# Attention, two routed expert layers and a state-space scan in one kernel

A Trainium2 kernel in raw Bass, and a series of changes to it. Each change is traced through the code, then its result is given.

The kernel attends over four sequences of 512 tokens and normalises the result. It applies a first expert layer, a state-space block and a second expert layer, and each expert layer adds a shared expert to the top-two routed ones. Every engine runs its own program, and explicit semaphores order them; `layers(name, per_layer)` lets both layers share one semaphore, with layer 1's waits offset by `per_layer`. In `routing()` the Vector engine turns the top-two choices into positions and builds `lane_oh` and `marks` in the `work` buffer. The Tensor engine multiplies them over 32 groups in `table()` to find which token row each lane of each 128-lane slot holds. The Vector engine reads that table back after `table_ps`, and the routed expert steps follow.

## The inputs

The reference program's inputs, by name, type and shape:

~~~text
L0_attn_x: float32 [4, 512, 128]
L0_attn_W_qkv: float32 [384, 128]
L0_attn_W_out: float32 [128, 128]
L0_ffn_shared_w1: float32 [512, 128]
L0_ffn_shared_w2: float32 [128, 512]
L0_ffn_experts_w1: float32 [8, 512, 128]
L0_ffn_experts_w2: float32 [8, 128, 512]
L0_ffn_gate_w: float32 [8, 128]
L1_attn_norm_w: float32 [128]
L1_attn_W_in: float32 [128, 512]
L1_attn_conv_w: float32 [256, 1, 4]
L1_attn_W_x: float32 [256, 96]
L1_attn_W_dt: float32 [64, 256]
L1_attn_b_dt: float32 [256]
L1_attn_A_log: float32 [256, 16]
L1_attn_D_param: float32 [256]
L1_attn_W_out: float32 [256, 128]
L1_ffn_w_router: float32 [128, 8]
L1_ffn_w_gate: float32 [8, 128, 512]
L1_ffn_w_up: float32 [8, 128, 512]
L1_ffn_w_down: float32 [8, 512, 128]
L1_ffn_ws_gate: float32 [128, 512]
L1_ffn_ws_up: float32 [128, 512]
L1_ffn_ws_down: float32 [512, 128]
~~~

## The kernel

This version passes the check below. Parts that the changes do not touch are left out, as marked.

~~~python
import numpy as np
import concourse.bass as bass
from concourse import mybir
from contextlib import ExitStack, contextmanager
F32 = mybir.dt.float32
BF16 = mybir.dt.bfloat16
I32 = mybir.dt.int32
U32 = mybir.dt.uint32
ALU = mybir.AluOpType
ACT = mybir.ActivationFunctionType
AXX = mybir.AxisListType.X
ds = bass.ds
P = 128
D = 128
NB = 4
S = 512
QT = S // P
T = NB * S
NT = T // P
NE = 8
HID = 512
HB = HID // P
ROUTED = (2 * T + NE * (P - 1)) // P
PAIRS = 2 * NT
RING = 8
BACK = 4 * T
EI = 256
EH = EI // P
NS = 16
KC = 4
DTR = 64
BC = 2 * NS
LN_EPS = 1e-5
RMS_EPS = 1e-6
SCALE = float(D) ** -0.5
NEVER = -3.0e38
class Steps:
    def __init__(self, eng, sem):
        self.eng, self.sem, self.n, self.marks = eng, sem, 0, 0
    def mark(self, ins):
        ins.then_inc(self.sem, 1)
        self.n = self.n + 1
        self.marks += 1
    def link(self, ins):
        self.mark(ins)
        self.eng.wait_ge(self.sem, self.n)
    @contextmanager
    def loop(self, lo, hi, per):
        base, before = self.n, self.marks
        with self.eng.Fori(0, hi - lo) as i:
            self.n = base + i * per
            yield i + lo
            assert self.marks - before == per, (self.marks - before, per)
        self.n = base + (hi - lo) * per
class Share:
    def __init__(self, sem, base):
        self.sem, self.base = sem, base
    def at(self, n):
        return self.sem, n + self.base
def build(nc, a, out):
    ctx = ExitStack()
    with ctx:
        def sb(name, shape, dt=F32):
            return ctx.enter_context(nc.sbuf_tensor(name, shape, dt))
        def sem(name):
            return ctx.enter_context(nc.semaphore(name))
        xn_rows = nc.dram_tensor("xn_rows", (T, D), F32).ap()
        y_choice = nc.dram_tensor("y_choice", (2 * T, D), F32).ap()
        bc_rows = nc.dram_tensor("bc_rows", (NB * NS, 2 * S), F32).ap()
# ... lines 70 to 99 left out
        stats_n = sb("stats_n", [P, QT])
        mv = sb("mv", [P, QT, 2])
        rstd = sb("rstd", [P, QT])
        shift = sb("shift", [P, QT])
        half = sb("half", [P, 2, NT])
        eps = sb("eps", [P, 2, NT])
        logits = sb("logits", [P, NT, NE])
        rank8 = sb("rank8", [P, NE]); rank8i = sb("rank8i", [P, NE], I32)
        slot_row = sb("slot_row", [P, ROUTED]); slot_rowi = sb("slot_rowi", [P, ROUTED], I32)
        eq = sb("eq", [P, NT, NE]); sc = sb("sc", [P, NT, NE]); l2 = sb("l2", [P, NT, NE])
        oh = [sb(f"oh{k}", [P, NT, NE]) for k in range(2)]
        mm = [sb(f"mm{k}", [P, NT]) for k in range(2)]
        ms = [sb(f"ms{k}", [P, NT]) for k in range(2)]
        mask = sb("mask", [P, NE, NT])
        gap = sb("gap", [P, NT]); egap = sb("egap", [P, NT]); den = sb("den", [P, NT]); zsum = sb("zsum", [P, NT])
        gates = [sb(f"gates{k}", [P, NT]) for k in range(2)]
        carry = sb("carry", [P, NE, NT])
        incl = sb("incl", [P, NE, NT])
        cnt_i = sb("cnt_i", [P, NE], I32); cnt = sb("cnt", [P, NE]); ends = sb("ends", [P, NE]); offs = sb("offs", [P, NE])
        pos = sb("pos", [P, NT, NE]); posk = sb("posk", [P, NT, NE]); posf = sb("posf", [P, 2, NT])
        posi = sb("posi", [P, PAIRS], I32); lane_i = sb("lane_i", [P, PAIRS], I32); slot_i = sb("slot_i", [P, PAIRS], I32)
        lane = sb("lane", [P, PAIRS], BF16); slot_of = sb("slot_of", [P, PAIRS], BF16)
        counti = sb("counti", [P, P], I32); count_up = sb("count_up", [P, P], BF16)
        group_i = sb("group_i", [P, PAIRS], I32); group_no = sb("group_no", [P, PAIRS], BF16)
        row_i = sb("row_i", [P, 1], I32); row_no = sb("row_no", [P, 1])
        slot_ef = sb("slot_ef", [P, ROUTED])
        held = sb("held", [P, ROUTED]); vacant = sb("vacant", [P, ROUTED])
        held_i = sb("held_i", [P, ROUTED], U32); source = sb("source", [P, ROUTED], U32)
        dest = sb("dest", [P, ROUTED], U32)
        slot_e = sb("slot_e", [P, ROUTED], I32)
        xin = [rows[:, (QT + k) * D:(QT + k + 1) * D] for k in range(4)] + [normed[:, k, :] for k in range(4)]
        xT = [sb(f"xT{k}", [P, P]) for k in range(2)]
        wide = sb("wide", [P, 8 * HID])
        th, ga, hs, hT = ([wide[:, (2 * j + k) * HID:(2 * j + k + 1) * HID] for k in range(2)] for j in range(4))
        yout = [sb(f"yout{k}", [P, D]) for k in range(4)] + [pre[:, k, :] for k in range(4)]
        work = sb("work", [P, 12 * 1024])
        def area(at, *shape):
            n = int(np.prod(shape))
            v = work[:, at:at + n]
            if len(shape) == 2:
                v = v.rearrange("p (a b) -> p a b", a=shape[0])
            return v
        past = area(11792, ROUTED, NE)
        xb = area(0, QT, D)
        xbT = area(512, S)
# ... lines 145 to 148 left out
        mx = area(6656, QT); nmx = area(6660, QT); rs = area(6664, QT); rinv = area(6668, QT)
        lane_oh = area(2048, 2048).bitcast(BF16).rearrange("p (g r) -> p g r", g=PAIRS)
        slot_oh = area(4096, PAIRS * ROUTED // 2).bitcast(BF16).rearrange("p (g s) -> p g s", g=PAIRS)
        marks = area(4736, PAIRS * ROUTED).bitcast(BF16).rearrange("p (g c s) -> p g c s", g=PAIRS, c=2)
        sT = [area(6720 + 2048 * k, HB, S) for k in range(2)]
        base = [wide[:, 0:T], area(0, T)]
# ... lines 155 to 169 left out
        def halves_in(w, at):
            return w[:, at:at + EH * S].rearrange("p (h t) -> p h t", h=EH)
# ... lines 172 to 176 left out
        ps = ctx.enter_context(nc.psum_tensor("ps", [P, 8, 512], F32))
        def bank(k, n=512):
            return ps[:, k, 0:n]
        dbu = ps[:, 1:3, :]
        du = ps[:, 4:6, :]
        LOOSE = (0, 3)
        def tile_of(ap, t):
            return ap[:, ds(t * D, D)]
        def x_tile(t):
            return x_all[:, ds(t * D, D)]
        def x_seq(b):
            return x_all[:, ds(b * QT * D, QT * D)].rearrange("p (q w) -> p q w", w=D)
        def tiles(ap):
            return ap.rearrange("p (q d) -> p q d", d=D)
        def layers(name, per_layer):
            s = sem(name)
            return [Share(s, l * per_layer) for l in range(2)]
        def fetches(k):
            return (ROUTED - k + RING - 1) // RING
        ld_x = sem("ld_x"); ld_gate = sem("ld_gate"); ld_att = sem("ld_att"); ld_f0 = sem("ld_f0"); ld_f1 = sem("ld_f1"); ld_ss = sem("ld_ss")
        consts = sem("consts"); diag_set = sem("diag_set")
        w_ps = sem("w_ps"); w_set = sem("w_set")
        pool_step = sem("pool_step"); dve_step = sem("dve_step"); act_step = sem("act_step")
        xb_loaded = sem("xb_loaded"); xbT_ps = sem("xbT_ps"); xbT_set = sem("xbT_set")
        qm_ps = sem("qm_ps"); qmT_set = sem("qmT_set"); v_ps = sem("v_ps"); v_set = sem("v_set")
        scores_ps = sem("scores_ps"); nmax_set = sem("nmax_set"); probs_set = sem("probs_set")
        pT_ps = sem("pT_ps"); pT_set = sem("pT_set"); ctx_ps = sem("ctx_ps"); ctx_added = sem("ctx_added")
        stats_set = layers("stats_set", NB); rstd_set = layers("rstd_set", NB)
        normed_set = layers("normed_set", NB); kept = layers("kept", NB)
        xs_stored = layers("xs_stored", 16 * NB)
        nT_ps = layers("nT_ps", NB); nT_set = layers("nT_set", NB)
        logit_ps = layers("logit_ps", NB); logits_set = layers("logits_set", NB)
        mask_set = layers("mask_set", 1); count_ps = layers("count_ps", 1)
        counts_taken = layers("counts_taken", 1)
        gap_set = layers("gap_set", 1); egap_set = layers("egap_set", 1)
        onehot_set = layers("onehot_set", 1); table_ps = layers("table_ps", 1)
        expert_set = layers("expert_set", 1); idx_set = layers("idx_set", 1)
        sh_ps = layers("sh_ps", NB * HB); gate_set = layers("gate_set", 0); sT_set = layers("sT_set", NB * HB)
        sy_ps = layers("sy_ps", NB); base_set = layers("base_set", NB)
        xin_loaded_ = [layers(f"xin_loaded{k}", 16 * fetches(k)) for k in range(RING)]
        xin_loaded = [[r[l] for r in xin_loaded_] for l in range(2)]
        x_ps = layers("x_ps", ROUTED); xT_set = layers("xT_set", ROUTED)
        h_ps = layers("h_ps", ROUTED); th_set = layers("th_set", 0)
        hs_set = layers("hs_set", ROUTED); hT_ps = layers("hT_ps", ROUTED)
        hT_set = layers("hT_set", ROUTED); y_ps = layers("y_ps", ROUTED)
        yout_set = layers("yout_set", ROUTED)
        ys_sent_ = [layers(f"ys_sent{k}", 16 * fetches(k)) for k in range(RING)]
        ys_sent = [[r[l] for r in ys_sent_] for l in range(2)]
        gathered_ = [layers(f"gathered{k}", NB // 2 * 32) for k in range(2)]
        gathered = [[r[l] for r in gathered_] for l in range(2)]
        fix_mid = sem("fix_mid")
        var_set = layers("var_set", 2)
        std_set = layers("std_set", 2); layer_out = layers("layer_out", NB)
        out_stored = sem("out_stored")
        taps_ps = sem("taps_ps"); taps_set = sem("taps_set"); bias_set = sem("bias_set"); pull_set = sem("pull_set"); rms_set = sem("rms_set")
        a_set = sem("a_set"); xn_set = sem("xn_set")
        xn_ps = sem("xn_ps"); xnT_set = sem("xnT_set"); z_ps = sem("z_ps")
# ... lines 234 to 244 left out
        def slot_steps(step):
            for i in range(-2, ROUTED + 1):
                step(i)
        before_ps, tiles_ps = (ps[:, 0, P + k * NT * NE:P + (k + 1) * NT * NE] for k in range(2))
        GROUPS = (((0, 1), (1, NB)), tuple((b, b + 1) for b in range(NB)))
        def valid(i, n=ROUTED):
            return 0 <= i < n
        def wait_pos(eng, s, value):
            if value <= 0:
                return
            eng.wait_ge(*s.at(value))
        @block.sync
        def _(sp):
            def load_seq(b):
                if not isinstance(b, int):
                    sp.wait_ge(xbT_ps, b)
                sp.dma_start(xb, a["x"][ds(b * S, S), :].rearrange("(q p) d -> p q d", p=P)).then_inc(xb_loaded, 16)
            def load_weights(done, *pairs):
                for dst, name in pairs:
                    sp.dma_start(dst[:], a[name]).then_inc(done, 16)
# ... lines 265 to 275 left out
            def keep_rows(l, b):
                sp.wait_ge(*normed_set[l].at(b + 1))
                sp.dma_start(xn_rows[ds(b * S, S), :].rearrange("(q p) d -> p q d", p=P),
                             x_seq(b) if l else normed[:, :, :]).then_inc(xs_stored[l].sem, 16)
# ... lines 280 to 295 left out
            def spread_rows(b):
# ... lines 297 to 301 left out
                for j in range(NS):
# ... lines 303 to 305 left out
                    if n >= 4:
                        sp.wait_ge(hc_set, n - 3)
                    sp.dma_start(bc_all[j % 4], bc_rows[n:n + 1, :].to_broadcast([P, 2 * S])).then_inc(bc_loaded[j % 4], 16)
            for b in range(NB):
                spread_rows(b)
# ... lines 311 to 317 left out
        def _(pe):
# ... lines 319 to 335 left out
            def turn_rows(l, b):
                pe.wait_ge(*normed_set[l].at(b + 1))
                for q in range(QT):
                    last = tr(ps[:, 5, q * P:(q + 1) * P], normed[:, q, :], ident[:, :])
                last.then_inc(nT_ps[l].sem, 1)
            def score_rows(l, b):
                pe.wait_ge(*nT_set[l].at(b + 1))
                for q in range(QT):
                    last = mm_(ps[:, 6, q * NE:(q + 1) * NE], nT_all[:, b * S + q * P:b * S + (q + 1) * P], gate[l][:, :],
                               start=True, stop=True)
                last.then_inc(logit_ps[l].sem, 1)
                pe.wait_ge(*logits_set[l].at(b + 1))
            def router(l, b):
                turn_rows(l, b)
                score_rows(l, b)
# ... lines 351 to 405 left out
            pe.wait_ge(ld_gate, 32)
            for b in range(1, NB - 1):
                attend(b, False, False)
            attend(NB - 1, False, True)
            pe.wait_ge(ld_f0, 32)
            shared_up(0, 0, (0, 1, 2))
            turn_rows(0, NB - 1)
            shared_up(0, 0, (3,))
            score_rows(0, NB - 1)
            def moe(l):
                wa, wb, wc = ((w1, None, w2), (wg, wu, wd))[l]
                hbank = (4, 6)
                pe.wait_ge(*((ld_f0, 32), (ld_f1, 48))[l])
                def counts():
                    pe.wait_ge(*mask_set[l].at(1))
                    if l == 0:
                        pe.wait_ge(*sT_set[0].at(HB))
                    flat = mask[:, :, :].rearrange("p e t -> p (e t)")
                    mm_(before_ps, before[:, :], flat, start=True, stop=True)
                    mm_(tiles_ps, ones[:, :], flat, start=True, stop=True).then_inc(count_ps[l].sem, 1)
                def table():
                    pe.wait_ge(*onehot_set[l].at(1))
                    for g in range(PAIRS):
                        last = mm_(ps[:, 1, 0:2 * ROUTED], lane_oh[:, g, :], marks[:, g, :, :].rearrange("p c s -> p (c s)"),
                                   start=(g == 0), stop=(g == PAIRS - 1))
                    last.then_inc(table_ps[l].sem, 1)
                if l == 0:
                    shared_up(l, 1, (0, 1, 2))
                else:
                    shared_up(l, 0, (3,))
                counts()
                shared_up(l, 1, (3,) if l == 0 else range(HB))
                shared_down(l, 0)
                if l == 0:
                    shared_up(l, 2)
                    shared_down(l, 1)
                    table()
                    shared_up(l, 3)
                else:
                    shared_up(l, 2, (0, 1))
                    table()
                    shared_down(l, 1)
                pe.wait_ge(*expert_set[l].at(1))
                pe.wait_ge(*counts_taken[l].at(1))
                pe.wait_ge(*base_set[l].at(2))
# ... lines 451 to 455 left out
                def expert_of(i):
                    if i not in expert:
                        expert[i] = pe.value_load(slot_e[0:1, i:i + 1], min_val=0, max_val=NE * HID)
                    return expert[i]
                def step(i):
# ... lines 461 to 466 left out
                    if valid(h):
# ... lines 468 to 471 left out
                        last = mm_(bank(hbank[0] + p), xT[p][:, :], wa[:, ds(e, HID)], start=True, stop=True)
                        if wb is not None:
                            last = mm_(bank(hbank[1] + p), xT[p][:, :], wb[:, ds(e, HID)], start=True, stop=True)
                        last.then_inc(h_ps[l].sem, 1)
# ... lines 476 to 494 left out
            pe.wait_ge(diag_set, 2 + EH)
            pe.wait_ge(*yout_set[0].at(ROUTED))
            for k in range(2):
                mm_(bank(6 + k), ones[:, :], tap_diag[:, k * 512:(k + 1) * 512], start=True, stop=True)
            mm_(ps[0:DTR + 1, LOOSE[1], 0:EI], ones[:, 0:DTR + 1], bias_diag, start=True, stop=True).then_inc(taps_ps, 1)
            pe.wait_ge(*hT_set[0].at(ROUTED))
            shared_down(0, 2)
            pe.wait_ge(bias_set, 1)
# ... lines 503 to 526 left out
            def project_z(x, h):
                if x > 0:
                    pe.wait_ge(relu_set, x)
                mm_(bank(LOOSE[h] if x > 0 else 6 + h), w_in[:, EI + h * P:EI + (h + 1) * P], xnT[:, KC - 1:KC - 1 + S],
                    start=True, stop=True).then_inc(z_ps, 1)
            def project_low(x):
                pe.wait_ge(xa_set, x * EH + EH)
                for h in range(EH):
                    last = mm_(ps[0:DTR + BC, LOOSE[0], :], w_x[:, h, :], xa[:, h, :], start=(h == 0), stop=(h == EH - 1))
                last.then_inc(low_ps, 1)
            def project_dt(x):
                pe.wait_ge(dts_set, x + 1)
                for h in (1, 0):
                    if h == 0:
                        pe.wait_ge(bc_set, x + 1)
                    last = mm_(bank(LOOSE[h]), w_dt[:, h * P:(h + 1) * P], dts[:, :], start=True, stop=True)
                last.then_inc(dl_ps, 1)
# ... lines 544 to 568 left out
            def add_up(n, j):
                pe.wait_ge(hc_set, n + 1)
                for h in range(EH):
                    last = mm_(bank(6 + h), ident[:, :], hc[j % 4][:, h, :], start=False, stop=(j == NS - 1))
                last.then_inc(y_sum, 1)
# ... lines 574 to 629 left out
        def _(act):
            A = nc.scalar.activation
            steps = Steps(act, act_step)
            def cp(dst, src, **kw):
                return A(dst, src, ACT.Copy, **kw)
            act.wait_ge(w_ps, 1)
            cp(wqk[:, :], bank(5, P)).then_inc(w_set, 1)
            act.wait_ge(w_ps, 2)
            cp(wvo[:, :], bank(6, P)).then_inc(w_set, 1)
            def project(b):
                act.wait_ge(xbT_ps, b + 1)
                cp(xbT, bank(6)).then_inc(xbT_set, 1)
            def values(b):
                act.wait_ge(v_ps, b + 1)
                cp(v_all[:, ds(b * S, S)], bank(6)).then_inc(v_set, 1)
            def router(l, b, k=5):
                act.wait_ge(*nT_ps[l].at(b + 1))
                cp(nT_all[:, b * S:(b + 1) * S], bank(k)).then_inc(nT_set[l].sem, 1)
            def attend(b, first, final):
                def soften(q):
                    act.wait_ge(nmax_set, b * QT + (q + 1))
                    A(probs[:, q, :], bank(q), ACT.Exp, bias=nmx[:, q:q + 1], scale=SCALE,
                      accum_out=rs[:, q:q + 1]).then_inc(probs_set, 1)
                for q in range(QT - 1):
# ... lines 654 to 672 left out
            def shared_silu(l, b, blocks=range(HB)):
                for j in blocks:
                    n = b * HB + j
                    act.wait_ge(*sh_ps[l].at(n + 1))
                    if l == 0:
                        if b >= 2:
                            act.wait_ge(*sy_ps[0].at(b - 1))
                        A(sT[b % 2][:, j, :], bank(4 + j if b else j), ACT.Silu).then_inc(sT_set[0].sem, 1)
                    else:
                        if n >= 2:
                            act.wait_ge(*sT_set[1].at(n - 1))
                        A(th[j % 2], bank(4 + j % 2), ACT.Silu)
                        cp(ga[j % 2], bank(6 + j % 2)).then_inc(gate_set[1].sem, 1)
# ... lines 686 to 689 left out
            def moe(l):
                def exp_gaps():
                    act.wait_ge(*gap_set[l].at(1))
                    A(egap[:, :], gap[:, :], ACT.Exp).then_inc(egap_set[l].sem, 1)
                    if l:
                        act.wait_ge(*gap_set[l].at(2))
                        A(sc[:, :, :], l2[:, :, :], ACT.Exp).then_inc(egap_set[l].sem, 1)
                def step(i):
                    h, t, y = i + 1, i, i - 1
                    if valid(h):
                        p = h % 2
                        act.wait_ge(*h_ps[l].at(h + 1))
                        if l:
                            wait_pos(act, hs_set[l], h - 1)
                            A(th[p], bank(4 + p), ACT.Silu).then_inc(th_set[l].sem, 1)
                        else:
                            wait_pos(act, hT_ps[l], h - 1)
                            A(hs[p], bank(4 + p), ACT.Silu).then_inc(hs_set[l].sem, 1)
                    if valid(t):
                        p = i % 2
                        act.wait_ge(*hT_ps[l].at(t + 1))
                        wait_pos(act, y_ps[l], t - 1)
                        cp(hT[p], bank(2 + p)).then_inc(hT_set[l].sem, 1)
                    if valid(y):
                        q = y % RING
                        act.wait_ge(*y_ps[l].at(y + 1))
                        wait_pos(act, ys_sent[l][q], y // RING * 16)
                        cp(yout[q][:, :], bank(y_bank[l][y % 2], D)).then_inc(yout_set[l].sem, 1)
                shared_silu(l, 1)
                shared_silu(l, 2, (0, 1) if l else range(HB))
                exp_gaps()
                if l:
                    act.wait_ge(*sT_set[1].at(2 * HB + 2))
                else:
                    shared_silu(l, 3)
                slot_steps(step)
            def last_norm(b):
                act.wait_ge(pull_set, b + 2)
                for t in range(b * QT, b * QT + QT):
                    last = A(x_tile(t), tile_of(base[1], t), ACT.Identity, bias=pull[:, t:t + 1], scale=inv2[:, 0, t:t + 1])
                last.then_inc(layer_out[1].sem, 1)
            moe(0)
            act.wait_ge(ld_ss, 16 * 10)
            A(a_neg[:, :], a_log[:, :], ACT.Exp).then_inc(a_set, 1)
            act.wait_ge(taps_ps, 1)
            cp(w_dt[DTR:DTR + 1, :], ps[DTR:DTR + 1, LOOSE[1], 0:EI]).then_inc(bias_set, 1)
            def scale_rows(x):
                if x == 0:
                    act.wait_ge(pull_set, 1)
                    for q in range(QT):
                        last = A(xn[:, q, :], tile_of(base[0], q), ACT.Identity, bias=pull[:, q:q + 1],
                                 scale=inv2[:, 1, q:q + 1])
                else:
                    act.wait_ge(rms_set, 1)
                    act.wait_ge(*layer_out[0].at(x + 1))
                    act.wait_ge(xn_ps, x)
                    for q in range(QT):
                        last = A(xn[:, q, :], x_tile(x * QT + q), ACT.Copy, scale=rms[:, x * QT + q:x * QT + q + 1])
                last.then_inc(xn_set, 1)
            def take_xnT(x):
                act.wait_ge(xn_ps, x + 1)
                A(xnT[:, KC - 1:KC - 1 + S], bank(LOOSE[0]), ACT.Copy, scale=norm_w[:, 0:1]).then_inc(xnT_set, 1)
            def activate(x):
                for h in range(EH):
                    act.wait_ge(conv_ps, x * EH + (h + 1))
                    A(xa[:, h, :], bank(LOOSE[h]), ACT.Silu).then_inc(xa_set, 1)
            def activate_z(x, halves=range(EH)):
                for h in halves:
                    act.wait_ge(z_ps, x * EH + (h + 1))
                    if x >= 2:
                        act.wait_ge(yg_set, x - 1)
                    A(zs[x % 2][:, h, :], bank(LOOSE[h] if x > 0 else 6 + h), ACT.Silu).then_inc(zs_set, 1)
            def take_low(x):
                act.wait_ge(low_ps, x + 1)
                cp(dts[0:DTR, :], ps[0:DTR, LOOSE[0], :]).then_inc(dts_set, 1)
                if x > 0:
                    act.wait_ge(bc_stored, x * 32)
                cp(bc[DTR:DTR + BC, :], ps[DTR:DTR + BC, LOOSE[0], :]).then_inc(bc_set, 1)
            def soft_parts(x):
# ... lines 769 to 773 left out
                act.wait_ge(act_step, steps.n)
                steps.link(A(u2, u1, ACT.Exp, scale=-1.0))
                if x == 0:
                    A(u1, u2, ACT.Identity, bias=1.0).then_inc(soft_one, 1)
                else:
# ... lines 779 to 781 left out
                    steps.link(A(u1, u2, ACT.Identity, bias=1.0))
                    A(u3, u1, ACT.Copy, bias=-1.0).then_inc(soft_one, 1)
            def soft_log(x):
                act.wait_ge(soft_one, x + 1)
                A(u1 if x > 0 else u3, u1, ACT.Ln).then_inc(soft_ln, 1)
            def apply_norm(b):
                act.wait_ge(*rstd_set[1].at(b + 1))
                act.wait_ge(o_added, b + 1)
                for q in range(QT):
                    last = A(x_tile(b * QT + q), pre[:, q, :], ACT.Identity, bias=shift[:, q:q + 1], scale=rstd[:, q:q + 1])
                last.then_inc(normed_set[1].sem, 1)
            def take_du(x):
                act.wait_ge(step_set, x)
                act.wait_ge(dbu_set, x * NS)
                cp(du, u1).then_inc(du_set, 1)
            def decay(n, j):
                if n >= 3:
                    act.wait_ge(st_set, n - 2)
                for h in range(EH):
                    lo = 1 if h else 0
                    last = A(dA[n % 3][:, h, lo:S], delta[n // NS % 2][:, h, lo:S], ACT.Exp, scale=a_neg[:, j + h * NS:j + h * NS + 1])
                last.then_inc(dA_set, 1)
            def states(b):
# ... lines 805 to 847 left out
            moe(1)
            act.wait_ge(*hs_set[1].at(ROUTED))
            shared_silu(1, 2, (2, 3))
            shared_silu(1, 3)
# ... lines 852 to 854 left out
        def _(dve):
            V = nc.vector
            steps = Steps(dve, dve_step)
            link = steps.link
            def take_qm(b):
                dve.wait_ge(qm_ps, b + 1)
                V.tensor_copy(qmT, bank(5)).then_inc(qmT_set, 1)
            def take_logits(l, b, k=6):
                dve.wait_ge(*logit_ps[l].at(b + 1))
                V.tensor_copy(logits[:].rearrange("p t e -> p (t e)")[:, ds(b * QT * NE, QT * NE)],
                              ps[:, k, 0:QT * NE]).then_inc(logits_set[l].sem, 1)
# ... lines 866 to 873 left out
            NORM_STEPS = QT
            def norm_apply(l, b):
                dve.wait_ge(*rstd_set[l].at(b + 1))
                for q in range(QT):
                    last = V.tensor_scalar(normed[:, q, :], pre[:, q, :], mv[:, q, 0:1], rstd[:, q:q + 1],
                                           ALU.subtract, ALU.mult)
                last.then_inc(normed_set[l].sem, 1)
            def reuse(l, b):
                dve.wait_ge(*xs_stored[l].at(b * 16 + 16))
                dve.wait_ge(*kept[l].at(b + 1))
            def attend_norm(b, between=lambda: None):
                dve.wait_ge(ctx_ps, b * QT + QT)
                for q in range(QT):
# ... lines 887 to 894 left out
            ATT_NORM = NORM_STEPS
            def attend(b, first, final):
                for q in range(QT):
                    dve.wait_ge(scores_ps, b * QT + (q + 1))
                    link(V.reduce_max(mx[:, q:q + 1], bank(q), AXX))
                    V.tensor_scalar(nmx[:, q:q + 1], mx[:, q:q + 1], -SCALE, None, ALU.mult).then_inc(nmax_set, 1)
                if not final:
                    take_qm(b + 1)
# ... lines 903 to 913 left out
            link(V.memset(carry[:, :, 0:1], 0.0))
            link(V.tensor_copy(count_up[:, :], counti[:, :]))
            link(V.tensor_copy(group_no[:, :], group_i[:, :]))
            link(V.tensor_copy(row_no[:, :], row_i[:, :]))
            take_qm(0)
            dve.wait_ge(ld_x, 16)
# ... lines 920 to 923 left out
            def last_but_one():
                take_logits(0, NB - 2)
                reuse(0, NB - 2)
            EARLY = NT - QT
            def top_two(t0, t1, done=link):
                n = t1 - t0
                own = slice(t0, t1)
                def over_e(ap):
                    return ap.unsqueeze(2).to_broadcast([P, n, NE])
                src = logits
                for k in range(2):
                    link(V.reduce_max(mm[k][:, own], src[:, own, :], AXX))
                    link(V.tensor_tensor(eq[:, own, :], src[:, own, :], over_e(mm[k][:, own]), ALU.is_equal))
                    link(V.tensor_tensor(sc[:, own, :], eq[:, own, :], rank8[:, :].unsqueeze(1).to_broadcast([P, n, NE]), ALU.mult))
                    link(V.reduce_max(ms[k][:, own], sc[:, own, :], AXX))
                    link(V.tensor_tensor(oh[k][:, own, :], sc[:, own, :], over_e(ms[k][:, own]), ALU.is_equal))
                    if k == 0:
                        link(V.scalar_tensor_tensor(out=l2[:, own, :].rearrange("p t e -> p (t e)"),
# ... lines 942 to 950 left out
            def moe(l):
                tok_exp = [P, NT, NE]
                def over_e(ap):
                    return ap.unsqueeze(2).to_broadcast(tok_exp)
                def over_t(ap):
                    return ap.unsqueeze(1).to_broadcast(tok_exp)
                def routing():
                    dve.wait_ge(*logits_set[l].at(NB))
# ... lines 959 to 964 left out
                    flat = "p e t -> p (e t)"
                    link(V.tensor_tensor_scan(incl[:, :, :].rearrange(flat), carry[:, :, :].rearrange(flat), tiles_ps,
                                              0.0, ALU.mult, ALU.add))
                    link(V.tensor_scalar(cnt_i[:, :], incl[:, :, NT - 1], float(P - 1), None, ALU.add))
                    link(V.tensor_scalar(cnt_i[:, :], cnt_i[:, :], 7, None, ALU.arith_shift_right))
                    link(V.tensor_scalar(cnt[:, :], cnt_i[:, :], float(P), None, ALU.mult))
                    link(V.tensor_tensor_scan(ends[:, :], ones[:, 0:NE], cnt[:, :], 0.0, ALU.mult, ALU.add))
                    link(V.tensor_tensor(offs[:, :], ends[:, :], cnt[:, :], ALU.subtract))
                    link(V.tensor_tensor(incl[:, :, :].rearrange(flat), incl[:, :, :].rearrange(flat), tiles_ps, ALU.subtract))
                    V.tensor_tensor(pos[:, :, :], incl[:, :, :].rearrange("p e t -> p t e"),
                                    before_ps.rearrange("p (e t) -> p t e", e=NE), ALU.add).then_inc(counts_taken[l].sem, 1)
                    dve.wait_ge(*counts_taken[l].at(1))
                    link(V.tensor_tensor(pos[:, :, :], pos[:, :, :], over_t(offs[:, :]), ALU.add))
                    for k in range(2):
                        link(V.tensor_tensor(posk[:, :, :], pos[:, :, :], oh[k][:, :, :], ALU.mult))
                        link(V.reduce_sum(posf[:, k, :], posk[:, :, :], AXX))
                    link(V.tensor_copy(posi[:, :], posf[:, :, :].rearrange("p k t -> p (k t)")))
                    V.tensor_scalar(lane_i[:, :], posi[:, :], P - 1, None, ALU.bitwise_and)
                    link(V.tensor_scalar(slot_i[:, :], posi[:, :], 7, None, ALU.arith_shift_right))
                    V.tensor_copy(lane[:, :], lane_i[:, :])
                    link(V.tensor_copy(slot_of[:, :], slot_i[:, :]))
                    by_lane, by_slot = [P, PAIRS, P], [P, PAIRS, ROUTED]
                    link(V.tensor_tensor(slot_oh, slot_of[:, :].unsqueeze(2).to_broadcast(by_slot),
                                         count_up[:, 0:ROUTED].unsqueeze(1).to_broadcast(by_slot), ALU.is_equal))
                    V.tensor_tensor(marks[:, :, 0, :], slot_oh, group_no[:, :].unsqueeze(2).to_broadcast(by_slot), ALU.mult)
                    V.tensor_scalar(marks[:, :, 1, :], slot_oh, row_no[:, 0:1], None, ALU.mult)
                    V.tensor_tensor(lane_oh, lane[:, :].unsqueeze(2).to_broadcast(by_lane),
                                    count_up[:, :].unsqueeze(1).to_broadcast(by_lane), ALU.is_equal).then_inc(onehot_set[l].sem, 1)
                    shp = [P, ROUTED, NE]
                    link(V.tensor_tensor(past[:, :, :], slot_row[:, :].unsqueeze(2).to_broadcast(shp),
                                         ends[:, :].unsqueeze(1).to_broadcast(shp), ALU.is_ge))
                    link(V.reduce_sum(slot_ef[:, :], past[:, :, :], AXX))
                    V.tensor_scalar(slot_e[:, :], slot_ef[:, :], float(NE - 1), float(HID),
                                    ALU.min, ALU.mult).then_inc(expert_set[l].sem, 1)
                    dve.wait_ge(*table_ps[l].at(1))
                    V.tensor_copy(vacant[:, :], ps[:, 1, ROUTED:2 * ROUTED])
                    link(V.tensor_scalar(held[:, :], ps[:, 1, 0:ROUTED], float(P), None, ALU.mult))
                    link(V.tensor_tensor(held[:, :], held[:, :], vacant[:, :], ALU.add))
                    link(V.tensor_scalar(held_i[:, :], held[:, :], -1.0, 0.0, ALU.add, ALU.max))
                    link(V.tensor_scalar(source[:, :], held_i[:, :], T - 1, None, ALU.bitwise_and))
                    link(V.tensor_scalar(vacant[:, :], held[:, :], 0.0, float(BACK), ALU.is_equal, ALU.mult))
                    V.scalar_tensor_tensor(out=dest[:, :], in0=held[:, :], scalar=-1.0, in1=vacant[:, :],
                                           op0=ALU.add, op1=ALU.add).then_inc(idx_set[l].sem, 1)
                def gating():
                    dve.wait_ge(*egap_set[l].at(1))
                    if l:
                        dve.wait_ge(*egap_set[l].at(2))
                        link(V.reduce_sum(zsum[:, :], sc[:, :, :], AXX))
                        link(V.tensor_scalar(zsum[:, :], zsum[:, :], 1e-8, 1.0, ALU.mult, ALU.add))
                        link(V.tensor_tensor(den[:, :], zsum[:, :], egap[:, :], ALU.add))
                    else:
                        link(V.tensor_scalar(den[:, :], egap[:, :], 1.0, None, ALU.add))
                    link(V.reciprocal(gates[0][:, :], den[:, :]))
                    link(V.tensor_tensor(gates[1][:, :], gates[0][:, :], egap[:, :], ALU.mult))
# ... lines 1019 to 1044 left out
            def add_base(l, b):
                dve.wait_ge(*sy_ps[l].at(b + 1))
                dve.wait_ge(*(normed_set if l else kept)[l].at(b + 1))
                V.tensor_tensor(tiles(base[l][:, b * S:(b + 1) * S]), x_seq(b), tiles(bank(2 + b % 2)),
                                ALU.add).then_inc(base_set[l].sem, 1)
# ... lines 1050 to 1064 left out
            def variances(l, g):
                first, end = GROUPS[l][g]
                dve.wait_ge(dve_step, steps.n)
                v = all_mv[:, first * QT:end * QT, 1]
                V.tensor_scalar(spread[:, 1, first * QT:end * QT], v, 1.0 + RMS_EPS, RMS_EPS * LN_EPS, ALU.mult, ALU.add)
                V.tensor_scalar(spread[:, 0, first * QT:end * QT], v, LN_EPS, None, ALU.add).then_inc(var_set[l].sem, 1)
            def pull_mean(l, g):
                first, end = GROUPS[l][g]
                own = slice(first * QT, end * QT)
                dve.wait_ge(*std_set[l].at(g + 1))
                V.scalar_tensor_tensor(out=pull[:, own], in0=all_mv[:, own, 0], scalar=-1.0, in1=inv2[:, 1 - l, own],
                                       op0=ALU.mult, op1=ALU.mult).then_inc(pull_set, 1)
# ... lines 1077 to 1092 left out
            dve.wait_ge(a_set, 1)
            link(V.tensor_scalar(a_neg[:, :], a_neg[:, :], -1.0, None, ALU.mult))
            dve.wait_ge(taps_ps, 1)
            V.memset(xnT[:, 0:KC - 1], 0.0)
            V.tensor_tensor(w_conv[:, :, :], ps[:, 6:8, :].rearrange("p b (k e) -> p (b k) e", e=EI),
                            w_in[:, 0:EI].unsqueeze(1).to_broadcast([P, KC, EI]), ALU.mult).then_inc(taps_set, 1)
            def hand_over():
                dve.wait_ge(soft_one, 1)
# ... lines 1101 to 1107 left out
            def gate_sum(b):
                dve.wait_ge(y_sum, b * NS + NS)
                dve.wait_ge(zs_set, b * EH + EH)
                V.tensor_tensor(yg, ps[:, 6:8, :], zs[b % 2], ALU.mult).then_inc(yg_set, 1)
# ... lines 1112 to 1119 left out
            def state(n, j, between):
# ... lines 1121 to 1123 left out
                if n >= NS and j == 0:
                    dve.wait_ge(du_set, n // NS)
                V.tensor_tensor(dbu, du, bc_all[j % 4][:, 0:S].unsqueeze(1).to_broadcast([P, EH, S]), ALU.mult)\
                    .then_inc(dbu_set, 1)
                between()
# ... lines 1129 to 1170 left out
        def _(pool):
            G = nc.gpsimd
# ... lines 1173 to 1188 left out
            G.iota(counti[:, :], pattern=[[1, P]], base=0, channel_multiplier=0).then_inc(consts, 1)
            G.iota(group_i[:, :], pattern=[[1, PAIRS]], base=0, channel_multiplier=0).then_inc(consts, 1)
            G.iota(row_i[:, :], pattern=[[1, 1]], base=1, channel_multiplier=1).then_inc(consts, 1)
            G.iota(slot_rowi[:, :], pattern=[[P, ROUTED]], base=0, channel_multiplier=0).then_inc(consts, 1)
            def diagonals():
                pool.wait_ge(ld_ss, 16 * 10)
                pool.wait_ge(*kept[0].at(NB))
                pool.wait_ge(*nT_set[0].at(NB))
                G.tensor_tensor(tap_diag.rearrange("p (k h e) -> p k h e", k=KC, h=EH),
                                ident[:, :].unsqueeze(1).unsqueeze(1).to_broadcast([P, KC, EH, P]),
                                conv[:, :, :].rearrange("p h k -> p k h").unsqueeze(3).to_broadcast([P, KC, EH, P]),
                                ALU.mult).then_inc(diag_set, 1)
                G.tensor_tensor(bias_diag.rearrange("p (h e) -> p h e", h=EH),
                                ident[:, :].unsqueeze(1).to_broadcast([P, EH, P]),
                                b_dt[:, :].unsqueeze(2).to_broadcast([P, EH, P]), ALU.mult).then_inc(diag_set, 1)
                for h in range(EH):
                    G.tensor_scalar(d_diag[h][:, :], ident[:, :], d_par[:, h:h + 1], None, ALU.mult)\
                        .then_inc(diag_set, 1)
            def inverse_std(l, b):
# ... lines 1208 to 1212 left out
                else:
                    link(pw)
                    link(G.tensor_tensor(shift[:, :], mv[:, :, 0], rstd[:, :], ALU.mult))
                    G.tensor_scalar(shift[:, :], shift[:, :], -1.0, None, ALU.mult).then_inc(rstd_set[l].sem, 1)
            def inverse_group(l, g):
                first, end = GROUPS[l][g]
                own = slice(first * QT, end * QT)
                pool.wait_ge(*var_set[l].at(g + 1))
                some = slice(0, 2 - l)
                G.tensor_tensor(inv2[:, some, own], spread[:, some, own], half[:, some, own], ALU.pow).then_inc(std_set[l].sem, 1)
            def shared_mult(b, blocks=range(HB)):
                for j in blocks:
                    pool.wait_ge(*gate_set[1].at(b * HB + j + 1))
                    if b >= 2:
                        pool.wait_ge(*sy_ps[1].at(b - 1))
                    G.tensor_tensor(sT[b % 2][:, j, :], th[j % 2], ga[j % 2], ALU.mult).then_inc(sT_set[1].sem, 1)
            def norm_attention():
                def one(b):
                    inverse_std(0, b)
                    pool.wait_ge(*normed_set[0].at(b + 1))
                    G.tensor_copy(x_seq(b), normed[:, :, :]).then_inc(kept[0].sem, 1)
# ... lines 1234 to 1249 left out
            def states(b):
                size = step_size(b + 1)
                for j in range(NS):
# ... lines 1253 to 1257 left out
                    G.tensor_tensor(hc[j % 4], st[n % 3],
                                    bc_all[j % 4][:, S:2 * S].unsqueeze(1).to_broadcast([P, EH, S]), ALU.mult).then_inc(hc_set, 1)
                    if j == 4 and b > 0:
                        inverse_std(1, b - 1)
                    if j in (8, 10, 11, 12) and b < NB - 1:
                        next(size)
            def state_space():
                for g in range(2):
                    inverse_group(0, g)
                for b in range(NB):
                    states(b)
                inverse_std(1, NB - 1)
            def moe(l):
# ... lines 1271 to 1277 left out
                pool.wait_ge(*xs_stored[l].at(16 * NB))
                for i in range(ROUTED + RING):
                    if i < ROUTED:
                        if i >= RING:
                            pool.wait_ge(*x_ps[l].at(i - RING + 1))
# ... lines 1283 to 1299 left out
def kernel(**inputs):
# ... lines 1301 to 1331 left out
    args = {k: nc.dram_tensor(f"in_{k}", v.shape, mybir.dt.from_np(v.dtype), kind="ExternalInput").ap()
            for k, v in put.items()}
    out = nc.dram_tensor("out", (T, D), F32, kind="ExternalOutput").ap()
# ... lines 1335 to 1338 left out
~~~

## The check

Each version is built for the chip and then run in the instruction-level simulator with its race detector on. The run must end, and the outputs must be finite and agree with the reference within bounds. A version can fail by a data race (a PSUM bank conflict among them), a semaphore race, a deadlock, NaN or inf, wrong values, a read of memory that it has not written, or a refusal by the build. The simulator fills memory that was never written with NaN and refuses most reads of bytes that still belong to an earlier tile.

## Change 1, to the kernel above

~~~diff
--- before.py
+++ after.py
@@ -24,6 +24,7 @@
 PAIRS = 2 * NT
 RING = 8
 BACK = 4 * T
+GROUP_PARTS = 4
 EI = 256
 EH = EI // P
 NS = 16
@@ -118,7 +119,7 @@
         cnt_i = sb("cnt_i", [P, NE], I32); cnt = sb("cnt", [P, NE]); ends = sb("ends", [P, NE]); offs = sb("offs", [P, NE])
         pos = sb("pos", [P, NT, NE]); posk = sb("posk", [P, NT, NE]); posf = sb("posf", [P, 2, NT])
         posi = sb("posi", [P, PAIRS], I32); lane_i = sb("lane_i", [P, PAIRS], I32); slot_i = sb("slot_i", [P, PAIRS], I32)
-        lane = sb("lane", [P, PAIRS], BF16); slot_of = sb("slot_of", [P, PAIRS], BF16)
+        lane = sb("lane", [P, PAIRS]); slot_of = sb("slot_of", [P, PAIRS], BF16)
         counti = sb("counti", [P, P], I32); count_up = sb("count_up", [P, P], BF16)
         group_i = sb("group_i", [P, PAIRS], I32); group_no = sb("group_no", [P, PAIRS], BF16)
         row_i = sb("row_i", [P, 1], I32); row_no = sb("row_no", [P, 1])
@@ -209,7 +210,7 @@
         mask_set = layers("mask_set", 1); count_ps = layers("count_ps", 1)
         counts_taken = layers("counts_taken", 1)
         gap_set = layers("gap_set", 1); egap_set = layers("egap_set", 1)
-        onehot_set = layers("onehot_set", 1); table_ps = layers("table_ps", 1)
+        slots_set = layers("slots_set", 1); marks_set = layers("marks_set", 1); onehot_set = layers("onehot_set", GROUP_PARTS); table_ps = layers("table_ps", 1)
         expert_set = layers("expert_set", 1); idx_set = layers("idx_set", 1)
         sh_ps = layers("sh_ps", NB * HB); gate_set = layers("gate_set", 0); sT_set = layers("sT_set", NB * HB)
         sy_ps = layers("sy_ps", NB); base_set = layers("base_set", NB)
~~~

The change adds `GROUP_PARTS`, stores `lane` as float32, declares `slots_set` and `marks_set`, and gives `onehot_set` a stride of `GROUP_PARTS` per layer. Two things are to be checked: whether the `tensor_tensor` that fills `lane_oh` compares a float32 `lane` with a bfloat16 `count_up` exactly, and whether the increments of `onehot_set` reach the value that `table()` waits for in each layer.

`lane` is copied from `lane_i`, which is `posi` masked with `P - 1`, so it holds integers from 0 to 127. `count_up` holds 0 to 127 in bfloat16, which is exact for integers up to 256. The Trainium skill's page on DVE scalar operands says a stream element is converted to fp32 on load according to its own dtype. `ALU.is_equal` therefore compares exact numbers, and this place holds.

`layers("onehot_set", GROUP_PARTS)` gives bases 0 and 4 over one semaphore. The `tensor_tensor` that fills `lane_oh` still carries one `.then_inc(onehot_set[l].sem, 1)` per layer, and `table()` still waits for `onehot_set[l].at(1)`. Layer 0 needs 1 and gets 1. Layer 1 needs 1 + 4 = 5, and its increment brings the count to 2.

The Tensor engine parks there, ahead of the matmul that raises `table_ps`. The Vector engine has spent its increment and goes on to `dve.wait_ge(*table_ps[l].at(1))`, which needs 2 and finds 1. Neither can move, so the run deadlocks in layer 1.

Verdict: it deadlocks.

Result: the version deadlocked.

~~~text
DeadlockException: Deadlock detected!
simulate(): machine quiescent with 50 timeline(s) still parked — deadlock:
  core 0 I-277: parked on SemWait { wait: SyncWait { sync_type: semaphore, id: 169, ant_name: Some("ys_sent0"), wait_mode: sem_ge_imm, wait_value: Some(160), wait_reg: None }, receive_overhead_ns: 0 }
  core 0 I-3211: parked on DeviceAcquire { device: Engine { engine: PE, component: WAIT_STAGE }, role: OTHER, parts: DeviceParts { mask: 65535, mode: 0 } }
  core 0 I-3211: parked on SemWait { wait: SyncWait { sync_type: semaphore, id: 143, ant_name: Some("onehot_set"), wait_mode: sem_ge_imm, wait_value: Some(5), wait_reg: None }, receive_overhead_ns: 29 }
  core 0 I-3212: parked on DeviceAcquire { device: Engine { engine: PE, component: WAIT_STAGE }, role: OTHER, parts: DeviceParts { mask: 65535, mode: 0 } }
[cut]
~~~

## Change 2, to the kernel above

This one passes the check and is taken as given; later changes start from it.

~~~diff
--- before.py
+++ after.py
@@ -24,6 +24,7 @@
 PAIRS = 2 * NT
 RING = 8
 BACK = 4 * T
+GROUP_PARTS = 4
 EI = 256
 EH = EI // P
 NS = 16
@@ -118,7 +119,7 @@
         cnt_i = sb("cnt_i", [P, NE], I32); cnt = sb("cnt", [P, NE]); ends = sb("ends", [P, NE]); offs = sb("offs", [P, NE])
         pos = sb("pos", [P, NT, NE]); posk = sb("posk", [P, NT, NE]); posf = sb("posf", [P, 2, NT])
         posi = sb("posi", [P, PAIRS], I32); lane_i = sb("lane_i", [P, PAIRS], I32); slot_i = sb("slot_i", [P, PAIRS], I32)
-        lane = sb("lane", [P, PAIRS], BF16); slot_of = sb("slot_of", [P, PAIRS], BF16)
+        lane = sb("lane", [P, PAIRS]); slot_of = sb("slot_of", [P, PAIRS], BF16)
         counti = sb("counti", [P, P], I32); count_up = sb("count_up", [P, P], BF16)
         group_i = sb("group_i", [P, PAIRS], I32); group_no = sb("group_no", [P, PAIRS], BF16)
         row_i = sb("row_i", [P, 1], I32); row_no = sb("row_no", [P, 1])
@@ -209,7 +210,7 @@
         mask_set = layers("mask_set", 1); count_ps = layers("count_ps", 1)
         counts_taken = layers("counts_taken", 1)
         gap_set = layers("gap_set", 1); egap_set = layers("egap_set", 1)
-        onehot_set = layers("onehot_set", 1); table_ps = layers("table_ps", 1)
+        slots_set = layers("slots_set", 1); marks_set = layers("marks_set", 1); onehot_set = layers("onehot_set", GROUP_PARTS); table_ps = layers("table_ps", 1)
         expert_set = layers("expert_set", 1); idx_set = layers("idx_set", 1)
         sh_ps = layers("sh_ps", NB * HB); gate_set = layers("gate_set", 0); sT_set = layers("sT_set", NB * HB)
         sy_ps = layers("sy_ps", NB); base_set = layers("base_set", NB)
@@ -424,8 +425,10 @@
                     mm_(before_ps, before[:, :], flat, start=True, stop=True)
                     mm_(tiles_ps, ones[:, :], flat, start=True, stop=True).then_inc(count_ps[l].sem, 1)
                 def table():
-                    pe.wait_ge(*onehot_set[l].at(1))
+                    pe.wait_ge(*marks_set[l].at(1))
                     for g in range(PAIRS):
+                        if g % (PAIRS // GROUP_PARTS) == 0:
+                            pe.wait_ge(*onehot_set[l].at(g // (PAIRS // GROUP_PARTS) + 1))
                         last = mm_(ps[:, 1, 0:2 * ROUTED], lane_oh[:, g, :], marks[:, g, :, :].rearrange("p c s -> p (c s)"),
                                    start=(g == 0), stop=(g == PAIRS - 1))
                     last.then_inc(table_ps[l].sem, 1)
@@ -716,6 +719,8 @@
                         wait_pos(act, ys_sent[l][q], y // RING * 16)
                         cp(yout[q][:, :], bank(y_bank[l][y % 2], D)).then_inc(yout_set[l].sem, 1)
                 shared_silu(l, 1)
+                act.wait_ge(*slots_set[l].at(1))
+                A(marks[:, :, 1, :], slot_oh, ACT.Copy, scale=row_no[:, 0:1]).then_inc(marks_set[l].sem, 1)
                 shared_silu(l, 2, (0, 1) if l else range(HB))
                 exp_gaps()
                 if l:
@@ -983,13 +988,15 @@
                     link(V.tensor_scalar(slot_i[:, :], posi[:, :], 7, None, ALU.arith_shift_right))
                     V.tensor_copy(lane[:, :], lane_i[:, :])
                     link(V.tensor_copy(slot_of[:, :], slot_i[:, :]))
-                    by_lane, by_slot = [P, PAIRS, P], [P, PAIRS, ROUTED]
-                    link(V.tensor_tensor(slot_oh, slot_of[:, :].unsqueeze(2).to_broadcast(by_slot),
-                                         count_up[:, 0:ROUTED].unsqueeze(1).to_broadcast(by_slot), ALU.is_equal))
+                    by_slot = [P, PAIRS, ROUTED]
+                    V.tensor_tensor(slot_oh, slot_of[:, :].unsqueeze(2).to_broadcast(by_slot),
+                                    count_up[:, 0:ROUTED].unsqueeze(1).to_broadcast(by_slot), ALU.is_equal).then_inc(slots_set[l].sem, 1)
+                    dve.wait_ge(*slots_set[l].at(1))
                     V.tensor_tensor(marks[:, :, 0, :], slot_oh, group_no[:, :].unsqueeze(2).to_broadcast(by_slot), ALU.mult)
-                    V.tensor_scalar(marks[:, :, 1, :], slot_oh, row_no[:, 0:1], None, ALU.mult)
-                    V.tensor_tensor(lane_oh, lane[:, :].unsqueeze(2).to_broadcast(by_lane),
-                                    count_up[:, :].unsqueeze(1).to_broadcast(by_lane), ALU.is_equal).then_inc(onehot_set[l].sem, 1)
+                    for g in range(PAIRS):
+                        hot = V.tensor_scalar(lane_oh[:, g, :], count_up[:, :], lane[:, g:g + 1], None, ALU.is_equal)
+                        if (g + 1) % (PAIRS // GROUP_PARTS) == 0:
+                            hot.then_inc(onehot_set[l].sem, 1)
                     shp = [P, ROUTED, NE]
                     link(V.tensor_tensor(past[:, :, :], slot_row[:, :].unsqueeze(2).to_broadcast(shp),
                                          ends[:, :].unsqueeze(1).to_broadcast(shp), ALU.is_ge))
~~~

## Change 3, on top of change 2

~~~diff
--- before.py
+++ after.py
@@ -119,7 +119,7 @@
         cnt_i = sb("cnt_i", [P, NE], I32); cnt = sb("cnt", [P, NE]); ends = sb("ends", [P, NE]); offs = sb("offs", [P, NE])
         pos = sb("pos", [P, NT, NE]); posk = sb("posk", [P, NT, NE]); posf = sb("posf", [P, 2, NT])
         posi = sb("posi", [P, PAIRS], I32); lane_i = sb("lane_i", [P, PAIRS], I32); slot_i = sb("slot_i", [P, PAIRS], I32)
-        lane = sb("lane", [P, PAIRS]); slot_of = sb("slot_of", [P, PAIRS], BF16)
+        lane = sb("lane", [P, PAIRS], BF16); slot_of = sb("slot_of", [P, PAIRS], BF16)
         counti = sb("counti", [P, P], I32); count_up = sb("count_up", [P, P], BF16)
         group_i = sb("group_i", [P, PAIRS], I32); group_no = sb("group_no", [P, PAIRS], BF16)
         row_i = sb("row_i", [P, 1], I32); row_no = sb("row_no", [P, 1])
~~~

The change declares `lane` as bfloat16 where it was float32, while `lane[:, g:g + 1]` remains the per-partition scalar of the `tensor_scalar` that fills `lane_oh`. Two things are to be checked: whether the build accepts a bfloat16 scalar operand for `ALU.is_equal`, and whether every lane number from 0 to 127 is exact in `lane` and matches its entry in `count_up`.

The instruction is `V.tensor_scalar(lane_oh[:, g, :], count_up[:, :], lane[:, g:g + 1], None, ALU.is_equal)`. The Trainium skill's page on DVE scalar operands says a `[P, 1]` pointer scalar is read at its own dtype and converted to fp32 on load, and lists bfloat16 among the types probed bit-exact. Two pointer scalars would have to share a dtype, but here the second scalar is `None`. `lane[:, g:g + 1]` starts at a multiple of 2 bytes, its element size. The operand is legal.

`lane_i` is `posi` masked with `P - 1`, so it lies in 0 to 127, and bfloat16's 8 significant bits hold every integer up to 256. The copy into `lane` loses nothing. `count_up` comes from an `iota` of 0 to 127 with `channel_multiplier=0`, so each partition holds every lane number once. One entry per row of `lane_oh[:, g, :]` becomes 1 and the others 0.

The copy into `lane` stands ahead of the linked copy into `slot_of` and the wait on `slots_set`. The increments of `onehot_set` remain four per layer, at `g` = 7, 15, 23 and 31.

Verdict: it passes the check.

Result: the version passed the check.

## Change 4, on top of change 2

~~~diff
--- before.py
+++ after.py
@@ -425,10 +425,8 @@
                     mm_(before_ps, before[:, :], flat, start=True, stop=True)
                     mm_(tiles_ps, ones[:, :], flat, start=True, stop=True).then_inc(count_ps[l].sem, 1)
                 def table():
-                    pe.wait_ge(*marks_set[l].at(1))
+                    pe.wait_ge(*onehot_set[l].at(1))
                     for g in range(PAIRS):
-                        if g % (PAIRS // GROUP_PARTS) == 0:
-                            pe.wait_ge(*onehot_set[l].at(g // (PAIRS // GROUP_PARTS) + 1))
                         last = mm_(ps[:, 1, 0:2 * ROUTED], lane_oh[:, g, :], marks[:, g, :, :].rearrange("p c s -> p (c s)"),
                                    start=(g == 0), stop=(g == PAIRS - 1))
                     last.then_inc(table_ps[l].sem, 1)
~~~

The change replaces the waits of `table()` on `marks_set` and on each part of `onehot_set` with one wait for `onehot_set[l].at(1)`. Two things are to be checked: whether that wait orders the write of `lane_oh[:, g, :]` before its matmul for every `g`, and whether the Scalar engine's write of `marks[:, :, 1, :]` is ordered before the matmuls that read it.

The `tensor_scalar` instructions raise `onehot_set` at `g` = 7, 15, 23 and 31. The remaining wait, `onehot_set[l].at(1)`, is met by the first of these, so it covers `lane_oh` for groups 0 to 7. The matmuls for `g` = 8 to 31 read 24 groups that this wait does not order. This is a fault, first met at `g` = 8.

`marks[:, :, 1, :]` is written by the Scalar engine after `slots_set`, and that Activation raises `marks_set`, which `table()` no longer waits for. The Vector engine's loop waits for `slots_set` too and takes nothing from the Activation, so its count says nothing about that write. What the Tensor engine takes from the Scalar engine before layer 0's `table()` ends with sequence 1's `sT`, read by `shared_down(l, 1)` and written in `shared_silu(l, 1)`, ahead of the Activation.

The matmul at `g` = 0 reads `marks[:, 0, :, :]`, whose second half is that unordered write in `work`. It comes eight matmuls before the first unordered `lane_oh`, so this race is met first. On a chip, too, the matmul could read stale rows.

Verdict: it fails with a data race.

Result: the version failed with a data race.

~~~text
RaceCondition: Single-core race (core 0)
READ(work) without proper synchronization with prior op WRITE(work) which is Activation instruction #57, but this READ is only synchronized with Activation instructions through #56.
Prior Instruction I-5534 : ACT Activation wait:S[slots_set]>=1 out=[dt.bfloat16@work_set+9511:[[24576, 128], [78, 32], [1, 39]]] in=[dt.bfloat16@work_set+8192:[[24576, 128], [1, 1248]], 0, dt.float32@row_no_set:[[1, 128], [1, 1]], 0] func=ActivationFunctionType.Copy  update:S[marks_set]++1
Current Instruction I-677 :  PE Matmult wait:S[onehot_set]>=1 out=[dt.float32@ps_set+512:[[4096, 128], [1, 78]]] in=[dt.bfloat16@work_set+9472:[[24576, 128], [1, 78]], dt.bfloat16@work_set+4096:[[24576, 128], [1, 128]]] start_tensor_calc=True stop_tensor_calc=False tile_size=(128, 128) tile_position=(0, 0) 
~~~
